# A change to a kernel

A Trainium2 kernel in raw Bass. Each change is traced through the code before it is run; then its result is given, and at the end why.

## The inputs

From the reference program:

~~~python
kernel_name = 'mk_adaln_attn_ffn_d2_seqx_r8_344e35'
~~~

The reference program's inputs, by name, type and shape:

~~~text
x: float32 [8, 128, 128]
cond_1024: float32 [8, 128]
L0_cond_router_W: float32 [256, 8]
L0_cond_router_bias: float32 [8]
L0_cond_w1: float32 [128, 256]
L0_cond_w3: float32 [128, 256]
L0_cond_w2: float32 [256, 128]
L0_cond_W1e: float32 [8, 128, 128]
L0_cond_W2e: float32 [8, 128, 128]
L0_attn_Win_f: float32 [512, 128]
L0_attn_convw_f: float32 [256, 4]
L0_attn_convb_f: float32 [256]
L0_attn_Wx_f: float32 [72, 256]
L0_attn_Wdt_f: float32 [256, 8]
L0_attn_bdt_f: float32 [256]
L0_attn_Alog_f: float32 [256, 32]
L0_attn_Dp_f: float32 [256]
L0_attn_Wout_f: float32 [128, 256]
L0_attn_ln_g_f: float32 [128]
L0_attn_ln_b_f: float32 [128]
L0_attn_Win_b: float32 [512, 128]
L0_attn_convw_b: float32 [256, 4]
L0_attn_convb_b: float32 [256]
L0_attn_Wx_b: float32 [72, 256]
L0_attn_Wdt_b: float32 [256, 8]
L0_attn_bdt_b: float32 [256]
L0_attn_Alog_b: float32 [256, 32]
L0_attn_Dp_b: float32 [256]
L0_attn_Wout_b: float32 [128, 256]
L0_attn_ln_g_b: float32 [128]
L0_attn_ln_b_b: float32 [128]
L0_attn_Wfuse: float32 [128, 256]
L0_attn_bfuse: float32 [128]
L0_cond2_Wx: float32 [128, 128]
L0_cond2_Wh: float32 [128, 128]
L0_cond2_b: float32 [128]
L0_ffn_weight: float32 [128, 128]
L1_cond_Wx: float32 [128, 512]
L1_cond_Wh: float32 [128, 512]
L1_cond_b: float32 [512]
L1_attn_Wr: float32 [128, 128]
L1_attn_Wk: float32 [128, 128]
L1_attn_Wv: float32 [128, 128]
L1_attn_Wo: float32 [128, 128]
L1_attn_decay: float32 [128]
L1_attn_ln_w: float32 [128]
L1_cond2_W1: float32 [128, 128]
L1_cond2_b1: float32 [128]
L1_cond2_W2: float32 [128, 128]
L1_cond2_b2: float32 [128]
L1_ffn_Wr: float32 [128, 8]
L1_ffn_router_bias: float32 [8]
L1_ffn_Wg: float32 [4, 128, 64]
L1_ffn_Wu: float32 [4, 128, 64]
L1_ffn_Wd: float32 [4, 64, 128]
L1_ffn_conv_w: float32 [4, 1, 128]
L1_ffn_conv_b: float32 [128]
~~~

## The kernel

This version passes the check below. Parts that the changes do not touch are left out, as marked.

~~~python
from contextlib import ExitStack
import concourse.bass as bass
from concourse import mybir
F32 = mybir.dt.float32
BF16 = mybir.dt.bfloat16
F16 = mybir.dt.float16
U32 = mybir.dt.uint32
ALU = mybir.AluOpType
ACT = mybir.ActivationFunctionType
AX_X = mybir.AxisListType.X
B, T, D = 8, 128, 128
N = B * T
HALF = N // 2
HB = B // 2
DI, NS, DC, DR = 256, 32, 4, 8
# ... lines 16 to 20 left out
PT = 16
PW, PIECES = PT * B, T // PT
# ... lines 23 to 26 left out
TH = T // 2
# ... lines 28 to 32 left out
def columns(parts):
    at, place = 0, {}
    for name, width in parts:
        place[name] = (at, at + width)
        at += width
    return place, at
# ... lines 39 to 42 left out
PACK1, W1 = columns([(f"{n}_{d}", w) for d in "fb" for n, w in MAMBA]
                    + [("WfT", 2 * D), ("bfuse", 1), ("WxR", D), ("WhR", D), ("bR", 1), ("WqT", D),
                       ("WxL", 4 * D), ("WhL", 4 * D), ("bL", D), ("WrT", D), ("WkT", D), ("WvT", D),
                       ("WoT", D), ("ln_w", 1), ("C1T", D), ("C2T", D), ("cb1", 1), ("cb2", 1),
                       ("fWr", E), ("frb", E), ("Wg", 256), ("Wu", 256), ("Wd", 256), ("fcw", DC), ("fcb", 1)])
CONF, WF = columns([("iota8", E), ("ident", 128), ("mean", 128), ("iotat", T), ("gate_lift", 1)])
CONB, WB = columns([("identb", 128), ("pick8", E * 128), ("less_mid", 3 * NS), ("less_lo", 3 * NS), ("pick46", 128),
                    ("gate_rows", G4 * CHB), ("pickpair", 256), ("pick32", NS * 128)])
def build(nc, pack0, pack1, conf, conb, rows, out):
    ctx = ExitStack()
    with ctx:
# ... lines 54 to 62 left out
        PS = ctx.enter_context(nc.psum_tensor("PS", [128, 8, 512], F32))
        def w(name):
            for src, place in ((p0, PACK0), (p1, PACK1), (cf, CONF), (cb, CONB)):
                if name in place:
                    a, b = place[name]
                    return src[:, a:b]
            raise KeyError(name)
        xT = w("xT")
        condT = w("condT")
        ident = w("ident")
        meanw = w("mean")
# ... lines 74 to 93 left out
        keep = sb("keep", [128, PW])
# ... lines 95 to 98 left out
        WfG = sb("WfG", [128, 2, D])
        bF = sb("bF", [128, 1])
        class Router:
# ... lines 102 to 126 left out
            def dve(self, eng, bias, bank, multiply, consts):
# ... lines 128 to 133 left out
                after(eng.tensor_tensor(self.sel[:, :, :], self.s[:, :, :],
                                        bias.unsqueeze(1).to_broadcast([128, 8, E]), ALU.add))
# ... lines 136 to 145 left out
                iota = w("iota8").unsqueeze(1).unsqueeze(1).to_broadcast([128, 8, 2, E])
                after(eng.tensor_tensor(self.hot[:, :, :, :], iota,
                                        self.idf[:, :, :].unsqueeze(3).to_broadcast([128, 8, 2, E]), ALU.is_equal))
# ... lines 149 to 156 left out
                after(eng.tensor_tensor(self.comb[:, :, :], self.ss[:, :, :],
                                        self.rec[:, :].unsqueeze(2).to_broadcast([128, 8, E]), ALU.mult))
                after(eng.tensor_tensor(self.mask[:, :, :], self.mask[:, :, :],
                                        self.flag[:, :].unsqueeze(2).to_broadcast([128, 8, E]), ALU.mult))
# ... lines 161 to 205 left out
        Hs = sb("Hs", [128, N])
# ... lines 207 to 221 left out
        spv, spe, spl = (place[:, :].rearrange("p (h t) -> p h t", h=2) for place in (hr, x2, Hs))
# ... lines 223 to 235 left out
        k_yz, k_o, k_sq, k_cen, k_var, k_rstd, k_n, k_fuse, k_x1 = (
            sem("back_" + n) for n in ("yz", "o", "sq", "cen", "var", "rstd", "n", "fuse", "x1"))
# ... lines 238 to 243 left out
        def pos(eng, s, v):
            if v > 0:
                eng.wait_ge(s, v)
        grow = spq[:, 0, :].rearrange("p (n h b) -> p n h b", h=2, b=B)
        f_grow, f_grown = sem("front_edge_decay"), sem("front_edge_decayed")
        def inputs(cf, shift):
            if cf < 2:
                return uin[1][:, cf * HB:(cf + 1) * HB, shift:shift + T]
            return uin[0][:, :, (cf - 2) * TH + shift:(cf - 1) * TH + shift]
        def block_inputs(cf, j):
            if cf < 2:
                return [(slice(0, 128), uin[1][:, cf * HB + j, DC - 1:])]
            return [(slice(i * TH, (i + 1) * TH),
                     uin[0][:, 2 * j + i, DC - 1 + (cf - 2) * TH:DC - 1 + (cf - 1) * TH]) for i in range(2)]
        def half(ap, cb, order="b t"):
            view = ap.rearrange(f"p ({order}) -> p b t", b=B)
            return view[:, :, (cb - 2) * TH:(cb - 1) * TH]
        def firsts(ap, cf):
            return ap.rearrange("p h (b t) -> p h b t", t=T if cf < 2 else TH)[:, :, :, 0]
# ... lines 263 to 268 left out
        def side_pe(eng, m, c):
            cf, cb, stage_b = stages(c, m)
            X = turn_bank(cf, m)
            if cf is not None:
                d = DIRS[cf]
                tag = "fb"[d]
                if m < 2 * DC + 1 and m != DC:
# ... lines 276 to 280 left out
                    elif m == 0:
                        eng.wait_ge(f_part, 3 * cf)
                        pos(eng, k_rstd, 2 * (cf - 2))
# ... lines 284 to 293 left out
                elif m in (15, 17):
# ... lines 295 to 301 left out
                    for b in range(2):
                        for part, tokens in block_inputs(cf, 2 * h + b):
                            mm = eng.matmul(X[part, b * DI:(b + 1) * DI], tokens, w("WinzT_" + tag), start=True,
                                            stop=True, skip_group_check=True)
                    mm.then_inc(f_zp, 1)
                elif m in (10, 11, 19, 20):
# ... lines 308 to 313 left out
                    mm = eng.matmul(X[0:width, :], w(name + tag)[:, h * width:(h + 1) * width], uc[:, cf % 2, h, :],
                                    start=(h == 0), stop=(h == 1), skip_group_check=True)
                    if h:
                        mm.then_inc(f_bc, 1)
                elif m in (21, 22):
                    i = m - 21
                    eng.wait_ge(f_part, 3 * cf + i + 1)
                    eng.matmul(X[0:96, :], w(("less_mid", "less_lo")[i])[0:96, :], bc3[:, cf % 2, :],
                               start=False, stop=True, skip_group_check=True).then_inc(f_sub, 1)
                elif m == 12:
                    eng.wait_ge(f_dtr, cf + 1)
                    for b in range(HB):
                        mm = eng.transpose(X[:, b * NS:(b + 1) * NS], dtr[0:NS, b * 128:(b + 1) * 128],
                                           ident[0:NS, 0:NS])
                    mm.then_inc(f_bt, 1)
                elif m in (27, 28):
                    q = m - 27
                    if q == 0:
                        eng.wait_ge(f_dtu, cf + 1)
                        eng.wait_ge(f_part, 3 * cf + 3)
                        pos(eng, k_rstd, 2 * (cf - 2) + 1)
                    else:
                        eng.wait_ge(f_dT, 2 * cf + 1)
                    for b in range(2):
                        for h in range(2):
                            at = b * DI + h * 128
                            mm = eng.transpose(X[:, at:at + 128],
                                               dtu[:, cf % 2, h, (2 * q + b) * 128:(2 * q + b + 1) * 128], ident)
# ... lines 342 to 353 left out
            if stage_b in (0, 1):
# ... lines 355 to 361 left out
                for b in range(HB):
                    mm = eng.transpose(X[:, b * 128:(b + 1) * 128],
                                       yz[:, b // 2, b % 2 * DI + h * 128:b % 2 * DI + (h + 1) * 128], ident)
# ... lines 365 to 371 left out
            elif stage_b == 3:
                eng.wait_ge(k_sq, cb + 1)
                eng.wait_ge(k_cen, cb + 1)
                eng.matmul(X, meanw, sq[:, :], start=True, stop=True).then_inc(k_var, 1)
            elif stage_b == 6:
                eng.wait_ge(k_rstd, 2 * cb + 1)
                eng.wait_ge(k_n, cb + 1)
                eng.matmul(X, WfG[:, 0, :], ln_f[:, :], start=True, stop=False)
                eng.matmul(X, WfG[:, 1, :], ln_b[:, :, (cb - 2) * TH:(cb - 1) * TH], start=False, stop=True)\
                   .then_inc(k_fuse, 1)
        def side_act(eng, m, c):
            cf, cb, stage_b = stages(c, m)
            X = turn_bank(cf, m)
            if cf is not None:
# ... lines 386 to 388 left out
                elif m in (3, 8):
                    h = (m - 3) // 5
                    eng.wait_ge(f_u, 2 * cf + h + 1)
                    pos(eng, f_z, 2 * cf - 1 + h)
# ... lines 393 to 402 left out
                elif m in (11, 20):
                    which = (m - 11) // 9
                    eng.wait_ge(f_bc, 2 * cf + which + 1)
                    if which == 0:
                        pos(eng, f_dtp, 2 * cf)
                        pos(eng, rows_out, 16 * cf)
                        eng.activation(dtr[:, :], X[0:BD, :], ACT.Copy).then_inc(f_dtr, 1)
                    else:
                        eng.activation(bc3[:, par, :], X[0:96, :], ACT.Copy).then_inc(f_part, 1)
                elif m in (21, 22):
                    eng.wait_ge(f_sub, 2 * cf + m - 20)
                    eng.activation(bc3[:, par, :], X[0:96, :], ACT.Copy).then_inc(f_part, 1)
                elif m == 12:
                    eng.wait_ge(f_bt, cf + 1)
                    pos(eng, s_st, staged(cf - 1))
                    eng.activation(BT[:, par, :, :], X[:, 0:HB * NS].rearrange("p (b n) -> p b n", n=NS), ACT.Copy)\
                       .then_inc(f_bT, 1)
                elif m in (27, 28):
                    q = m - 27
                    eng.wait_ge(f_dt_t, 2 * cf + q + 1)
                    pos(eng, s_st, staged(cf))
                    eng.activation(dtuT[:, 2 * q:2 * q + 2, :], X.rearrange("p (b i) -> p b i", i=DI), ACT.Copy)\
                       .then_inc(f_dT, 1)
                elif m in (13, 14):
                    h = m - 13
                    eng.wait_ge(f_dtp, 2 * cf + h + 1)
                    pos(eng, f_dt, cf)
# ... lines 430 to 439 left out
            if cf is not None and m == 19:
                for h in range(2):
                    eng.wait_ge(f_e, 2 * cf + h + 1)
                    pos(eng, f_dt, cf)
# ... lines 444 to 456 left out
            if stage_b in (0, 1):
# ... lines 458 to 460 left out
                pos(eng, k_n, cb)
                eng.activation(back[h], X, ACT.Copy).then_inc(k_back, 1)
            elif stage_b == 2:
                eng.wait_ge(k_o, cb + 1)
                eng.activation(sq[:, :], X, ACT.Square).then_inc(k_sq, 1)
                eng.activation(cen[:, :], X, ACT.Copy).then_inc(k_cen, 1)
# ... lines 467 to 472 left out
        def steps(eng, m, cf):
# ... lines 474 to 485 left out
            elif m == 25:
# ... lines 487 to 489 left out
                if cf == 3:
                    rates = Aneg[:, DIRS[cf], :].rearrange("p (h n) -> p n h", h=2)
                    eng.tensor_tensor(grow, rates.unsqueeze(3).to_broadcast([128, NS, 2, B]),
                                      firsts(dt_[:, par, :, :], cf).unsqueeze(1).to_broadcast([128, NS, 2, B]),
# ... lines 494 to 500 left out
        def normalise(eng, cb):
# ... lines 502 to 506 left out
            else:
                pos(eng, k_fuse, cb - 2)
# ... lines 509 to 515 left out
        def side_dve(eng, m, c):
# ... lines 517 to 531 left out
            if stage_b == 7:
                eng.wait_ge(k_fuse, cb - 1)
                eng.scalar_tensor_tensor(half(x1[:, :], cb, "t b"),
                                         PS[:, XB, :].rearrange("p (b t) -> p b t", t=TH), bF[:, 0:1],
                                         half(xT, cb), ALU.add, ALU.add).then_inc(k_x1, 1)
# ... lines 537 to 572 left out
        def moe_pool(eng):
# ... lines 574 to 592 left out
            for d, tag in enumerate("fb"):
                taps = w("taps_" + tag).rearrange("p (k i) -> p k i", i=DI)
                did(eng.tensor_tensor(taps, taps, w("WinuT_" + tag).unsqueeze(1).to_broadcast([128, DC, DI]),
# ... lines 596 to 600 left out
                for h in range(2):
                    did(eng.tensor_scalar(diagD[:, d, h, :], ident, col("Dp", d, h), 0.5, ALU.mult, ALU.mult))
# ... lines 603 to 605 left out
            for d, tag in enumerate("fb"):
                did(eng.tensor_scalar(WfG[:, d, :], w("WfT")[:, d * 128:(d + 1) * 128], col("ln_g", d, 0), None,
# ... lines 608 to 612 left out
            for th in range(2):
                if th:
# ... lines 615 to 627 left out
                    did(eng.tensor_scalar(w("Wd"), w("Wd"), 0.5, None, ALU.mult))
# ... lines 629 to 637 left out
        def moe_pe(eng):
            eng.wait_ge(pads, 1)
            eng.wait_ge(f_cond, 1)
            eng.matmul(PS[:, 0, 0:8 * E], ones[:, :], cw[:, :, :], start=True, stop=False,
                       skip_group_check=True)
            for t in range(8):
                mm = eng.matmul(PS[:, 0, t * E:(t + 1) * E], xT[:, t * 128:(t + 1) * 128], w("RWx"),
                                start=False, stop=True, skip_group_check=True)
            mm.then_inc(r0.logits, 1)
            def accumulate(j):
# ... lines 648 to 650 left out
                eng.matmul(PS[:, 6 + th, :], wt, mS[:, j % 2, :], start=(j == first[th]),
                           stop=(j == last[th]), skip_group_check=True).then_inc(m_acc, 1)
            def prepare(j):
                if j == PREP:
# ... lines 655 to 657 left out
                    eng.matmul(PS[:, 1, 0:B], w("C1T"), condT, start=True, stop=True, skip_group_check=True)
                    for i in range(2):
                        mm = eng.matmul(PS[:, 1, 16:17], w("WfT")[:, i * 128:(i + 1) * 128], col("ln_b", i, 0),
                                        start=(i == 0), stop=(i == 1), skip_group_check=True)
                    mm.then_inc(prep_pe, 1)
                elif j == PREP + 2:
                    eng.wait_ge(prep_dve, 2)
                    eng.wait_ge(prep_act, 8)
                    eng.matmul(PS[:, 1, 24:25], ones[:, :], asum[:, :], start=True, stop=True,
                               skip_group_check=True)
                    eng.wait_ge(prep_c2h, 1)
                    eng.matmul(PS[:, 1, 8:8 + B], w("C2T"), c2h[:, :], start=True, stop=True,
                               skip_group_check=True).then_inc(prep_pe, 1)
# ... lines 671 to 697 left out
        def moe_act(eng):
            def prepare(j):
# ... lines 700 to 718 left out
                elif j == PREP + 3:
# ... lines 720 to 723 left out
                    eng.activation(qscale[:, :], PS[:, 1, 24:25], ACT.Copy, scale=1.0 / (D * D))\
# ... lines 725 to 736 left out
        def moe_dve(eng):
# ... lines 738 to 784 left out
            eng.tensor_tensor(cw[:, :, :], condT.unsqueeze(2).to_broadcast([128, B, E]),
                              w("RWt").unsqueeze(1).to_broadcast([128, B, E]), ALU.mult).then_inc(f_cond, 1)
# ... lines 787 to 838 left out
        def lasts(ap):
            return ap.rearrange("p h (b t) -> p h b t", t=TH)[:, :, :, TH - 1]
# ... lines 841 to 862 left out
        def preload_rnn(eng, c):
            if c == 0:
                eng.wait_ge(k_x1, 1)
                eng.matmul(PS[:, XB, 0:2 * CHB], w("WxR"), x1[:, 0:2 * CHB], start=True, stop=False,
                           skip_group_check=True)
# ... lines 868 to 875 left out
            if c >= NCH // 2:
                eng.wait_ge(k_x1, 5)
            eng.matmul(rnn_bank(c), w("WxR"), x1[:, c * CHB:(c + 1) * CHB], start=True, stop=False,
                       skip_group_check=True)
        def rnn_step(eng, t):
# ... lines 881 to 883 left out
            eng.matmul(rnn_bank(c)[:, s * B:(s + 1) * B], w("WhR"), hr[:, (t - 1) * B:t * B] if t else condT,
                       start=False, stop=True, skip_group_check=True).then_inc(r_mm, 1)
# ... lines 886 to 890 left out
        def ternary(eng, c):
# ... lines 892 to 894 left out
            eng.matmul(ternary_bank(c), wq[:, :], hr[:, c * CHB:(c + 1) * CHB], start=(c > 0), stop=True,
                       skip_group_check=True).then_inc(r_ffn, 1)
# ... lines 897 to 902 left out
        def preload_bias(eng, c):
# ... lines 904 to 906 left out
            eng.matmul(gates(c), bL3[0:BR, :], w("gate_rows")[0:BR, :], start=True, stop=False,
                       skip_group_check=True)
        def preload_gate(eng, c, g):
            eng.matmul(gates(c).rearrange("p (s g b) -> p s g b", g=G4, b=B)[:, :, g, :],
                       WxLs[:, g * 128:(g + 1) * 128],
                       x2[:, c * CHB:(c + 1) * CHB].rearrange("p (s b) -> p s b", b=B), start=False,
                       stop=False, skip_group_check=True)
        def lstm_step(eng, t):
# ... lines 915 to 917 left out
            if t == 0:
                for g in range(G4):
                    mm = eng.matmul(into(g), WhLs[:, g * 128:(g + 1) * 128], H0[:, :], start=False,
                                    stop=True, skip_group_check=True)
            else:
                for part, ready, weights in ((0, l_hi, (0, 1, 2)), (1, l_lo, (0, 1))):
                    eng.wait_ge(ready, t)
                    for i in weights:
                        for g in range(G4):
                            mm = eng.matmul(into(g), Wh3[:, i, g * 128:(g + 1) * 128],
                                            hp[:, (t - 1) % 2, part, :], start=False, stop=True,
                                            skip_group_check=True)
            mm.then_inc(l_mm, 1)
        with nc.Block() as block:
            @block.sync
            def _(eng):
# ... lines 934 to 937 left out
                def fetch(g):
# ... lines 939 to 941 left out
                    if g in driven:
                        i = driven.index(g)
                        pos(eng, s_dbu, i - BROWS + 1)
                        eng.dma_start(Brow[:, i % BROWS, :], rows[c % 2, n, :].partition_broadcast(128))\
                           .then_inc(b_in[i % BROWS], 16)
                    if g in lent:
                        j = lent.index(g)
                        pos(eng, s_hp, j - CROWS + 1)
# ... lines 950 to 957 left out
            def _(eng):
                moe_pe(eng)
                def spread_c(g):
# ... lines 961 to 964 left out
                    pos(eng, s_hv, i)
                    eng.matmul(PS[:, CB, :], pick32[0:96, n * 128:(n + 1) * 128], bc3[:, c % 2, :],
                               start=True, stop=True).then_inc(s_c, 1)
                def add_y(g):
                    c, n = divmod(g, NS)
                    if n == 0:
                        pos(eng, k_yz, 2 * c)
                        eng.wait_ge(f_z, 2 * c + 2)
                    product_done(eng, g)
                    for q in range(2):
                        for b in range(2):
                            for h in range(2):
                                at = b * DI + h * 128
                                mm = eng.matmul(PS[:, YB[q], at:at + 128],
                                                hC[g % RING][:, h, (2 * q + b) * 128:(2 * q + b + 1) * 128], ident,
                                                start=(n == 0 and at == 0), stop=(n == NS - 1), is_transpose=True,
                                                skip_group_check=True)
                        mm.then_inc(s_y, 1)
                def add_u(c, q):
                    for b in range(2):
                        for h in range(2):
                            at = b * DI + h * 128
                            eng.matmul(PS[:, YB[q], at:at + 128],
                                       uc[:, c % 2, h, (2 * q + b) * 128:(2 * q + b + 1) * 128], diagD[:, DIRS[c], h, :],
                                       start=False, stop=False, skip_group_check=True)
                def turn(g):
                    c, n = divmod(g, NS)
                    j = turned.index(g)
                    pos(eng, s_h, g - 1)
                    for b in range(HB):
                        eng.wait_ge(s_st, 2 * j + b // 2 + 1)
                        for h in range(2):
                            mm = eng.matmul(PS[:, AB[g % 2] + h, b * 128:(b + 1) * 128],
                                            stage[(2 * j + b // 2) % 4][:, b % 2, h * 128:(h + 1) * 128], ident,
                                            start=(b == 0), stop=True, is_transpose=True, skip_group_check=True)
                    if c == 3:
                        eng.wait_ge(s_carry, n // 16 + 1)
                        for h in range(2):
                            mm = eng.matmul(PS[:, AB[g % 2] + h, :].rearrange("p (b t) -> p b t", t=TH)[:, :, 0], ident,
                                            grow[:, n, h, :], start=False, stop=True, skip_group_check=True)
# ... lines 1005 to 1037 left out
            def _(eng):
                moe_act(eng)
                def decay(g, h):
# ... lines 1041 to 1043 left out
                    pos(eng, s_h, g - 2 if g in turned else g - 1)
# ... lines 1045 to 1047 left out
                def scale_b(g):
# ... lines 1049 to 1055 left out
                    pos(eng, s_tu, j - 1)
# ... lines 1057 to 1075 left out
            def _(eng):
                moe_pool(eng)
                def drive(g):
# ... lines 1079 to 1083 left out
                    pos(eng, s_h, g - 2)
                    dr = eng.tensor_tensor(dBu[g % RING], dtu[:, c % 2, :, :],
                                           Brow[:, i % BROWS, :].unsqueeze(1).to_broadcast([128, 2, HALF]), ALU.mult)
# ... lines 1087 to 1101 left out
                    eng.tensor_tensor(grow[:, part, :, :], grow[:, part, :, :], edge[:, part, :, :], ALU.mult)\
                       .then_inc(s_carry, 1)
                def product(g):
                    j = lent.index(g)
                    eng.wait_ge(s_h, g + 1)
                    eng.wait_ge(c_in[j % CROWS], 16 * (j // CROWS + 1))
                    pos(eng, s_y, 2 * (g - 2))
                    eng.tensor_tensor(hC[g % RING], hst[g % RING],
                                      Crow[:, j % CROWS, :].unsqueeze(1).to_broadcast([128, 2, HALF]), ALU.mult)\
                       .then_inc(s_hp, 1)
                drive(0)
                drive(1)
                for g in range(ALL):
                    c, m = divmod(g, NS)
                    if g + 2 in driven:
                        drive(g + 2)
                    if c == 2 and m or (c, m) == (3, 0):
                        keep_edge(g - 1)
                    if g in lent:
                        product(g)
                    if (c, m) in ((2, 28), (3, 1)):
                        carry(c - 2)
                    side_pool(eng, m, c)
            @block.vector
            def _(eng):
                moe_dve(eng)
                def product(g):
                    i = kept.index(g)
                    eng.wait_ge(s_h, g + 1)
                    eng.wait_ge(s_c, i + 1)
                    pos(eng, s_y, 2 * (g - 2))
                    eng.tensor_tensor(hC[g % RING], hst[g % RING],
                                      PS[:, CB, :].unsqueeze(1).to_broadcast([128, 2, HALF]), ALU.mult)\
                       .then_inc(s_hv, 1)
                def scan(g):
                    eng.wait_ge(s_da, 2 * g + 2)
                    drive_done(eng, g)
                    product_done(eng, g - RING)
                    if 2 * NS <= g - RING < 3 * NS:
                        eng.wait_ge(s_edge, g - RING - 2 * NS + 1)
                    bank = flat(PS[:, AB[g % 2]:AB[g % 2] + 2, :])
                    a, b = (flat(dBu[g % RING]), bank) if g in turned else (bank, flat(dBu[g % RING]))
                    eng.tensor_tensor_scan(flat(hst[g % RING]), a, b, 0.0, ALU.mult, ALU.add).then_inc(s_h, 1)
                for g in range(ALL):
                    c, m = divmod(g, NS)
                    scan(g)
                    if g - 1 in kept:
                        product(g - 1)
                    if m == 1 and c:
                        gated(eng, c - 1)
                    side_dve(eng, m, c)
                    if (c, m) == (3, 27):
                        add_ternary(eng, 0)
                if ALL - 1 in kept:
# ... lines 1156 to 1162 stand in the diff
        res = sb("res", [128, N])
        def pair(name, shape, dt=F32):
            return [sb(f"{name}{i}", shape, dt) for i in range(2)]
        rr, kk, kv, kvs, cum, st, yy, sq2, rb, at, cva, cvb, m46, m7 = (
            pair("tail_" + n, [128, PW]) for n in (
                "r", "k", "kv", "kvs", "cum", "state", "y", "sq", "rstd", "attn", "conv", "tap", "pass", "relu"))
        var, lf, rs, nt, nu = (pair("tail_" + n, [128, 1]) for n in ("var", "lf", "rs", "nt", "nu"))
        tl, s2, sel2, top8, ha, hb, hs, cb2_, rest2 = (
            pair("tail_" + n, [128, E]) for n in ("tl", "s2", "sel", "top", "ha", "hb", "hs", "comb", "rest"))
        idx8 = pair("tail_idx", [128, 8], U32)
        idf2, den2 = pair("tail_idf", [128, 2]), pair("tail_den", [128, 1])
        parts2 = pair("tail_parts", [128, 3 * E], BF16)
        gT2 = pair("tail_gT", [3 * E, PW], BF16)
        tg, m1_, m3_ = (pair("tail_" + n, [128, 2 * PW]) for n in ("tg", "gu", "gated"))
        t_kv, t_r, t_k, t_v, t_kvs, t_car, t_cum, t_st, t_yy, t_sq, t_ms, t_n, t_y0, t_o, t_rb, t_at, t_x3, t_vv = (
            sem("tail_" + n) for n in ("kv_mm", "r", "k", "kv", "kvs", "carry", "cum", "state", "y", "sq", "ms",
                                       "newton", "guess", "wo", "rb", "attn", "x3", "v"))
        t_lg, t_tl, t_rt, t_tr, t_gT, t_gu, t_tg, t_m1, t_m2, t_pick, t_m3, t_acc, t_cv, t_pass, t_sum, t_res = (
            sem("tail_" + n) for n in ("logits", "tl", "route", "turned", "gT", "gu", "tg", "m1", "m2", "pick", "m3",
                                       "acc", "conv", "pass", "sum", "res"))
        t_dn, t_pass46, v_pad = sem("tail_den"), sem("tail_pass46"), sem("v_pad")
        stored = sem("stored")
        AB4, AB5, AB6, AB7 = (PS[:, i, :] for i in (4, 5, 6, 7))
        NEWTON, ROUTE = 11, 13
        def last_pe(eng, t):
            cb = PASSES - 1
            if t in (1, 2):
                h = t - 1
                eng.wait_ge(k_yz, 2 * cb + 2)
                for b in range(HB):
                    mm = eng.transpose(PS[:, (7, 0)[h], b * 128:(b + 1) * 128],
                                       yz[:, b // 2, b % 2 * DI + h * 128:b % 2 * DI + (h + 1) * 128], ident)
                mm.then_inc(k_turn, 1)
            elif 3 <= t < 11:
                j, h = divmod(t - 3, 2)
                at = slice(j * 128, (j + 1) * 128)
                eng.wait_ge(k_back, 2 * cb + h + 1)
                mm = eng.matmul(PS[:, 1, at], WoC[:, DIRS[cb], h, :], back[h][:, at], start=(t == 3), stop=(h == 1),
                                skip_group_check=True)
                if t == 10:
                    mm.then_inc(k_o, 1)
            elif 13 <= t < 17:
                at = slice((t - 13) * 128, (t - 12) * 128)
                eng.wait_ge(k_sq, cb + 1)
                mm = eng.matmul(PS[:, 7, at], meanw, sq[:, at], start=(t == 13), stop=True, skip_group_check=True)
                if t == 16:
                    mm.then_inc(k_var, 1)
            elif 20 <= t < 28:
                j, i = divmod(t - 20, 2)
                at = slice(j * 128, (j + 1) * 128)
                eng.wait_ge(k_n, cb + 1)
                mm = eng.matmul(PS[:, 6, at], WfG[:, i, :],
                                ln_b[:, 2 * j:2 * j + 2, TH:] if i else ln_f[:, at], start=(t == 20), stop=(i == 1),
                                skip_group_check=True)
                if t == 27:
                    mm.then_inc(k_fuse, 1)
        def last_act(eng, t):
            cb = PASSES - 1
            if t in (1, 2):
                h = t - 1
                eng.wait_ge(k_turn, 2 * cb + h + 1)
                eng.wait_ge(k_n, cb)
                eng.activation(back[h], PS[:, (7, 0)[h], :], ACT.Copy).then_inc(k_back, 1)
            elif t == 11:
                eng.wait_ge(k_o, cb + 1)
                eng.activation(sq[:, :], PS[:, 1, :], ACT.Square).then_inc(k_sq, 1)
            elif t == 12:
                eng.activation(cen[:, :], PS[:, 1, :], ACT.Copy).then_inc(k_cen, 1)
            elif t == 17:
                eng.wait_ge(k_var, cb + 1)
                eng.preload_act_table_set("natural_log_exp_and_others")
                eng.activation(sd[:, :], PS[:, 7, :], ACT.Ln, bias=eps[:, 0:1]).then_inc(k_rstd, 1)
                eng.wait_ge(k_rstd, 2 * cb + 1)
                eng.activation(sd[:, :], sd[:, :], ACT.Exp, scale=-0.5).then_inc(k_rstd, 1)
                eng.preload_act_table_set("exp_and_others")
        def last_dve(eng, t):
            cb = PASSES - 1
            if t == 0:
                gated(eng, cb)
            elif 28 <= t < 32:
                j = t - 28
                eng.wait_ge(k_fuse, 2)
                eng.scalar_tensor_tensor(half(x1[:, :], cb, "t b")[:, 2 * j:2 * j + 2, :],
                                         PS[:, 6, j * 128:(j + 1) * 128].rearrange("p (b t) -> p b t", t=TH),
                                         bF[:, 0:1], half(xT, cb)[:, 2 * j:2 * j + 2, :], ALU.add, ALU.add)\
                   .then_inc(k_x1, 1)
        def tail_at(part, eng, t):
            for p in range(PIECES):
                k = t - PT * (p + 1)
                if 0 <= k < TAIL:
                    part(eng, p, k)
        def bt(ap):
            return ap.rearrange("p (b t) -> p b t", t=PT)
        def tb(ap):
            return ap.rearrange("p (t b) -> p b t", b=B)
# ... lines 1258 to 1286 stand in the diff
            elif 19 <= k < 23:
                q = k - 19
                pos(eng, t_res, p)
                wt = w("Wg" if q < 2 else "Wu")[:, q % 2 * 128:(q % 2 + 1) * 128]
                mm = eng.matmul(AB7[:, q * PW:(q + 1) * PW], wt, vp[:, V], start=True, stop=True, skip_group_check=True)
                if q == 3:
                    mm.then_inc(t_gu, 1)
# ... lines 1294 to 1300 stand in the diff
                                         w("pick46")[0:3 * E, :], w("pick8")[0:3 * E, 7 * 128:8 * 128])):
# ... lines 1302 to 1320 stand in the diff
                eng.activation(sq2[i][:, :], yy[i][:, :], ACT.Square).then_inc(t_sq, 1)
            elif k == 11:
# ... lines 1323 to 1338 stand in the diff
            tail_dve_slot(eng, p, k)
            if p == PIECES - 1:
                tail_chain(eng, p, k)
        def tail_dve_slot(eng, p, k):
            i = p % 2
            V = slice(PAD + p * PW, PAD + (p + 1) * PW)
            def newton(n, ins):
                ins.then_inc(t_n, 1)
                eng.wait_ge(t_n, NEWTON * p + n)
            def route(n, ins):
# ... lines 1349 to 1355 stand in the diff
                eng.wait_ge(t_kvs, p + 1)
                if p:
                    eng.tensor_tensor(bt(kvs[i][:, :])[:, :, 0:1], bt(kvs[i][:, :])[:, :, 0:1],
                                      bt(cum[1 - i][:, :])[:, :, PT - 1:PT], ALU.add).then_inc(t_car, 1)
            elif k == 5:
                pos(eng, t_car, p)
                eng.tensor_tensor_scan(cum[i][:, :], keep[:, :], kvs[i][:, :], 0.0, ALU.mult, ALU.add)\
# ... lines 1363 to 1368 stand in the diff
                eng.wait_ge(t_ms, p + 1)
                newton(1, eng.tensor_scalar(var[i][:, :], AB4[:, 128:129], 4e-6, None, ALU.add))
                newton(2, eng.tensor_copy(lf[i][:, :], var[i][:, :].bitcast(U32)))
            elif k in (11, 12, 13):
                n = 3 * (k - 11) + 2
                eng.wait_ge(t_y0, p + 1)
                newton(n + 1, eng.scalar_tensor_tensor(nt[i][:, :], rs[i][:, :], var[i][:, 0:1], rs[i][:, :],
# ... lines 1376 to 1428 stand in the diff
        def tail_chain(eng, p, k):
            i, S = p % 2, slice(p * PW, (p + 1) * PW)
            V = slice(PAD + p * PW, PAD + (p + 1) * PW)
            ts = slice(p * PT, (p + 1) * PT)
            if k == 3:
                eng.wait_ge(t_v, p + 1)
                eng.tensor_tensor(bt(kvs[i][:, :]), tb(kv[i][:, :]),
                                  dinv[:, ts].unsqueeze(1).to_broadcast([128, B, PT]), ALU.mult).then_inc(t_kvs, 1)
            elif k == 6:
# ... lines 1438 to 1451 stand in the diff
                eng.wait_ge(t_pass, p + 1)
                eng.wait_ge(t_sum, 2 * p + 1)
                eng.tensor_tensor(cva[i][:, :], cva[i][:, :], m7[i][:, :], ALU.add).then_inc(t_sum, 1)
        def tail_pool(eng, p, k):
            i, S = p % 2, slice(p * PW, (p + 1) * PW)
            a0 = PACK1["fcw"][0]
            if p == 0 and k == 1:
# ... lines 1459 to 1465 stand in the diff
                    n += 1
                    ins.then_inc(t_cv, 1)
                    eng.wait_ge(t_cv, n)
                def tap(dst, q, second):
                    src, by = vp[:, p * PW + q * B:(p + 1) * PW + q * B], p1[:, a0 + q:a0 + q + 1]
                    if second is None:
                        return eng.tensor_scalar(dst[i][:, :], src, by, None, ALU.mult)
                    return eng.tensor_scalar(dst[i][:, :], src, by, second, ALU.mult, ALU.add)
                eng.wait_ge(v_pad, 1)
                eng.wait_ge(t_vv, p + 1)
                did(tap(cva, 0, w("fcb")))
                for q in range(1, DC):
                    did(tap(cvb, q, None))
                    did(eng.tensor_tensor(cva[i][:, :], cva[i][:, :], cvb[i][:, :], ALU.add))
                did(eng.tensor_tensor(cva[i][:, :], cva[i][:, :], x3[:, S], ALU.add))
        with nc.Block() as block:
            @block.tensor
            def _(eng):
                for c in range(LAG, NCH + LAG):
                    for s in range(CH):
                        t = (c - LAG) * CH + s
                        if t:
                            lstm_step(eng, t)
                        else:
                            preload_rnn(eng, LAG)
                        if c < NCH:
                            rnn_step(eng, c * CH + s)
                        if c <= NCH:
                            if s == 0:
                                ternary(eng, c - 1)
                            elif s == 1:
                                preload_bias(eng, c - 1)
                            elif s <= G4 + 1:
                                preload_gate(eng, c - 1, s - 2)
                        if s == CH - 2 and c + 1 < NCH:
                            preload_rnn(eng, c + 1)
                        last_pe(eng, t)
                        tail_at(tail_pe, eng, t)
                for t in range(T, T + AFTER):
                    tail_at(tail_pe, eng, t)
            @block.scalar
            def _(eng):
                for c in range(LAG, NCH + LAG):
                    for s in range(CH):
                        t = (c - LAG) * CH + s
                        eng.wait_ge(l_mm, t + 1)
                        if t >= 2:
                            eng.wait_ge(l_h, t - 1)
                        eng.activation(gt[:, t % 2, 0:G4, :],
                                       PS[:, LB[c % 2], s * G4 * B:(s + 1) * G4 * B]
                                       .rearrange("p (g b) -> p g b", b=B), ACT.Tanh, scale=1.0 / LIFT)\
                           .then_inc(l_g, 1)
                        if c < NCH:
# ... lines 1519 to 1523 left out
                for t in range(T, T + AFTER):
                    tail_at(tail_act, eng, t)
            @block.vector
            def _(eng):
                eng.memset(gt[:, 0, 4, :], 0.0).then_inc(l_c, 1)
                for c in range(LAG, NCH + LAG):
                    for s in range(CH):
# ... lines 1531 to 1546 left out
                        eng.tensor_tensor(Hs[:, t * B:(t + 1) * B], oo[:, :], tc[:, :], ALU.mult)\
# ... lines 1548 to 1550 left out
                        eng.tensor_tensor(hp[:, t % 2, 1, :], Hs[:, t * B:(t + 1) * B], hp[:, t % 2, 0, :],
# ... lines 1552 to 1556 left out
                for t in range(T, T + AFTER):
                    tail_at(tail_dve, eng, t)
            @block.gpsimd
            def _(eng):
                for t in range(T + AFTER):
# ... lines 1562 to 1565 left out
            def _(eng):
                for p in range(PIECES):
                    eng.wait_ge(t_res, p + 1)
                    eng.dma_start(out[:, p * PW:(p + 1) * PW], res[:, p * PW:(p + 1) * PW]).then_inc(stored, 16)
                eng.wait_ge(stored, 16 * PIECES)
def kernel(**inputs):
# ... lines 1572 to 1614 left out
    m1.update({
# ... lines 1616 to 1619 left out
        "WrT": x["L1_attn_Wr"].T, "WkT": x["L1_attn_Wk"].T, "WvT": x["L1_attn_Wv"].T, "WoT": x["L1_attn_Wo"].T,
# ... lines 1621 to 1624 left out
        "Wd": blocks(x["L1_ffn_Wd"].reshape(256, D)), "fcw": x["L1_ffn_conv_w"].reshape(DC, D).T,
# ... lines 1626 to 1629 left out
    mf = {"ident": eye, "mean": np.full((128, 128), 1.0 / 128, np.float32),
# ... lines 1631 to 1654 left out
~~~

## The check

Each version is built for the chip and then run in the instruction-level simulator with its race detector on. The run must end, and the outputs must be finite and agree with the reference within bounds. A version can fail by a data race, a semaphore race, a deadlock, NaN or inf, wrong values, a read of memory that it has not written, or a refusal by the build. The simulator fills memory that was never written with NaN and refuses most reads of bytes that still belong to an earlier tile.

## Change 1, to the kernel above

~~~diff
--- before.py
+++ after.py
@@ -1156,7 +1156,7 @@
                     product(ALL - 1)
         scopes.pop().close()
         scopes.pop().close()
-        TAIL, AFTER = 33, 33
+        TAIL, AFTER = 32, 32
         PAD = (DC - 1) * B
         x3 = sb("x3", [128, N])
         vp = sb("vp", [128, PAD + N])
@@ -1258,29 +1258,26 @@
         def tail_pe(eng, p, k):
             i, S = p % 2, slice(p * PW, (p + 1) * PW)
             V = slice(PAD + p * PW, PAD + (p + 1) * PW)
-            if k in (0, 1, 2):
+            if k in (0, 1, 3):
+                q = (0, 1, None, 2)[k]
                 if k == 0:
                     eng.wait_ge(l_h, (p + 1) * PT)
+                elif k == 3:
                     pos(eng, t_at, p)
-                elif k == 1:
-                    eng.wait_ge(t_r, p + 1)
-                else:
-                    eng.wait_ge(t_k, p + 1)
-                eng.matmul(AB5[:, k * PW:(k + 1) * PW], w(("WrT", "WkT", "WvT")[k]), Hs[:, S], start=True, stop=True,
-                           skip_group_check=True).then_inc(t_kv, 1)
+                eng.matmul(AB5[:, (1, 2, 0)[q] * PW:((1, 2, 0)[q] + 1) * PW], w(("WkT", "WvT", "WrT")[q]), Hs[:, S],
+                           start=True, stop=True, skip_group_check=True).then_inc(t_kv, 1)
             elif k == 9:
                 eng.wait_ge(t_sq, p + 1)
-                pos(eng, t_gT, p)
                 eng.matmul(AB4[:, 128:129], sq2[i][:, :], meanw[:, 0:1], start=True, stop=True,
                            skip_group_check=True).then_inc(t_ms, 1)
             elif k == 13:
-                eng.wait_ge(t_v, p + 1)
+                eng.wait_ge(t_r, p + 1)
                 eng.matmul(AB5[:, 0:PW], w("WoT"), yy[i][:, :], start=True, stop=True, skip_group_check=True)
             elif k == 14:
                 eng.wait_ge(t_n, NEWTON * (p + 1))
-                eng.matmul(AB5[:, PW:2 * PW], rs[i][:, :].to_broadcast([128, 128]), ident, start=True, stop=True,
+                eng.matmul(AB5[:, 3 * PW:4 * PW], rs[i][:, :].to_broadcast([128, 128]), ident, start=True, stop=True,
                            skip_group_check=True).then_inc(t_o, 1)
-            elif k == 17:
+            elif k == 18:
                 eng.wait_ge(t_vv, p + 1)
                 eng.matmul(AB4[:, 136:136 + E], vp[:, V], w("fWr"), start=True, stop=True, skip_group_check=True)\
                    .then_inc(t_lg, 1)
@@ -1294,7 +1291,7 @@
             elif k == 25:
                 eng.wait_ge(t_rt, ROUTE * (p + 1))
                 eng.transpose(PS[0:3 * E, 4, 192:256].bitcast(BF16), parts2[i][:, :], w("identb")).then_inc(t_tr, 1)
-            elif k == 26:
+            elif k == 27:
                 eng.wait_ge(t_gT, p + 1)
                 pos(eng, t_pass, p)
                 for q, sel in enumerate((w("pickpair")[0:3 * E, 0:128], w("pickpair")[0:3 * E, 128:256],
@@ -1302,19 +1299,20 @@
                     mm = eng.matmul(AB6[:, q * PW:(q + 1) * PW], sel, gT2[i][:, :], start=True, stop=True,
                                     skip_group_check=True)
                 mm.then_inc(t_pick, 1)
-            elif k == 31:
+            elif k in (29, 30):
+                q = k - 29
                 eng.wait_ge(t_m3, p + 1)
-                for q in range(2):
-                    mm = eng.matmul(AB7[:, 0:PW], w("Wd")[:, q * 128:(q + 1) * 128], m3_[i][:, q * PW:(q + 1) * PW],
-                                    start=(q == 0), stop=(q == 1), skip_group_check=True)
-                mm.then_inc(t_acc, 1)
+                mm = eng.matmul(AB7[:, 0:PW], w("Wd")[:, q * 128:(q + 1) * 128], m3_[i][:, q * PW:(q + 1) * PW],
+                                start=(q == 0), stop=(q == 1), skip_group_check=True)
+                if q:
+                    mm.then_inc(t_acc, 1)
         def tail_act(eng, p, k):
             i = p % 2
-            if k == 0:
-                eng.wait_ge(t_kv, 3 * p + 1)
+            if k == 4:
+                eng.wait_ge(t_kv, 3 * p + 3)
                 eng.activation(rr[i][:, :], AB5[:, 0:PW], ACT.Tanh, scale=0.5 / LIFT).then_inc(t_r, 1)
             elif k == 1:
-                eng.wait_ge(t_kv, 3 * p + 2)
+                eng.wait_ge(t_kv, 3 * p + 1)
                 eng.activation(kk[i][:, :], AB5[:, PW:2 * PW], ACT.Copy, scale=1.0 / (LIFT * LIFT)).then_inc(t_k, 1)
             elif k == 8:
                 eng.wait_ge(t_yy, p + 1)
@@ -1323,16 +1321,16 @@
                 eng.wait_ge(t_n, NEWTON * p + 2)
                 eng.activation(rs[i][:, :], lf[i][:, :], ACT.Exp, scale=-0.5 * LN2 / 2 ** 23, bias=eps[:, 1:2])\
                    .then_inc(t_y0, 1)
-            elif k == 14:
+            elif k == 15:
                 eng.wait_ge(t_o, p + 1)
-                eng.activation(rb[i][:, :], AB5[:, PW:2 * PW], ACT.Copy).then_inc(t_rb, 1)
-            elif k == 17:
+                eng.activation(rb[i][:, :], AB5[:, 3 * PW:4 * PW], ACT.Copy).then_inc(t_rb, 1)
+            elif k == 19:
                 eng.wait_ge(t_lg, p + 1)
                 eng.activation(tl[i][:, :], AB4[:, 136:136 + E], ACT.Tanh, scale=0.5).then_inc(t_tl, 1)
-            elif k == 22:
+            elif k == 23:
                 eng.wait_ge(t_gu, p + 1)
                 eng.activation(tg[i][:, :], AB7[:, 0:2 * PW], ACT.Tanh, scale=0.5).then_inc(t_tg, 1)
-            elif k == 25:
+            elif k == 26:
                 eng.wait_ge(t_tr, p + 1)
                 eng.activation(gT2[i][:, :], PS[0:3 * E, 4, 192:256].bitcast(BF16), ACT.Copy).then_inc(t_gT, 1)
         def tail_dve(eng, p, k):
@@ -1349,7 +1347,7 @@
                 ins.then_inc(t_rt, 1)
                 eng.wait_ge(t_rt, ROUTE * p + n)
             if k == 2:
-                eng.wait_ge(t_kv, 3 * p + 3)
+                eng.wait_ge(t_kv, 3 * p + 2)
                 eng.wait_ge(t_k, p + 1)
                 eng.tensor_tensor(kv[i][:, :], kk[i][:, :], AB5[:, 2 * PW:3 * PW], ALU.mult).then_inc(t_v, 1)
             elif k == 4:
@@ -1363,6 +1361,7 @@
                    .then_inc(t_cum, 1)
             elif k == 7:
                 eng.wait_ge(t_st, p + 1)
+                eng.wait_ge(t_r, p + 1)
                 eng.scalar_tensor_tensor(tb(yy[i][:, :]), tb(rr[i][:, :]), 1.0, bt(st[i][:, :]), ALU.add, ALU.mult)\
                    .then_inc(t_yy, 1)
             elif k == 10:
@@ -1376,53 +1375,53 @@
                                                        ALU.mult, ALU.mult))
                 newton(n + 2, eng.tensor_scalar(nu[i][:, :], nt[i][:, :], -0.5, 1.5, ALU.mult, ALU.add))
                 newton(n + 3, eng.tensor_tensor(rs[i][:, :], rs[i][:, :], nu[i][:, :], ALU.mult))
-            elif k == 14:
+            elif k == 15:
                 eng.wait_ge(t_rb, p + 1)
                 eng.tensor_tensor(at[i][:, :], rb[i][:, :], AB5[:, 0:PW], ALU.mult).then_inc(t_at, 1)
-            elif k == 17:
+            elif k == 19:
                 eng.wait_ge(t_tl, p + 1)
                 route(1, eng.tensor_scalar(s2[i][:, :], tl[i][:, :], 1.0, None, ALU.add))
                 route(2, eng.tensor_tensor(sel2[i][:, :], s2[i][:, :], bias2[:, :], ALU.add))
-            elif k == 18:
+            elif k == 20:
                 route(3, eng.max(top8[i][:, :], sel2[i][:, :]))
                 route(4, eng.max_index(idx8[i][:, :], top8[i][:, :], sel2[i][:, :]))
-            elif k == 19:
+            elif k == 21:
                 route(5, eng.tensor_copy(idf2[i][:, :], idx8[i][:, 0:2]))
                 for h, dst in enumerate((ha[i], hb[i])):
                     route(6 + h, eng.scalar_tensor_tensor(dst[:, :], w("iota8"), idf2[i][:, h:h + 1], s2[i][:, :],
                                                           ALU.is_equal, ALU.mult))
-            elif k == 20:
+            elif k == 22:
                 route(8, eng.tensor_tensor(hs[i][:, :], ha[i][:, :], hb[i][:, :], ALU.add))
                 route(9, eng.tensor_reduce(den2[i][:, :], hs[i][:, :], AX_X, ALU.add))
                 eng.tensor_scalar(den2[i][:, :], den2[i][:, :], 2e-9, None, ALU.add).then_inc(t_dn, 1)
-            elif k == 21:
+            elif k == 23:
                 eng.wait_ge(t_dn, 3 * p + 1)
                 eng.reciprocal(den2[i][:, :], den2[i][:, :]).then_inc(t_dn, 1)
                 eng.wait_ge(t_dn, 3 * p + 2)
                 eng.tensor_scalar(cb2_[i][:, :], hs[i][:, :], den2[i][:, 0:1], None, ALU.mult).then_inc(t_dn, 1)
                 eng.wait_ge(t_dn, 3 * p + 3)
                 route(10, eng.tensor_copy(parts2[i][:, 0:E], cb2_[i][:, :]))
-            elif k == 22:
+            elif k == 24:
                 route(11, eng.tensor_tensor(rest2[i][:, :], cb2_[i][:, :], parts2[i][:, 0:E], ALU.subtract))
                 route(12, eng.tensor_copy(parts2[i][:, E:2 * E], rest2[i][:, :]))
                 route(13, eng.tensor_tensor(parts2[i][:, 2 * E:], rest2[i][:, :], parts2[i][:, E:2 * E],
                                             ALU.subtract))
-            elif k == 24:
+            elif k == 25:
                 eng.wait_ge(t_tg, p + 1)
                 eng.scalar_tensor_tensor(m1_[i][:, :], tg[i][:, :], 1.0, AB7[:, 0:2 * PW], ALU.add, ALU.mult)\
                    .then_inc(t_m1, 1)
-            elif k == 27:
+            elif k == 26:
                 eng.wait_ge(t_m1, p + 1)
                 eng.tensor_tensor(m1_[i][:, :], m1_[i][:, :], AB7[:, 2 * PW:], ALU.mult).then_inc(t_m2, 1)
-            elif k == 30:
+            elif k == 28:
                 eng.wait_ge(t_m2, p + 1)
                 eng.wait_ge(t_pick, p + 1)
                 eng.tensor_tensor(m3_[i][:, :], m1_[i][:, :], AB6[:, 0:2 * PW], ALU.mult).then_inc(t_m3, 1)
-            elif k == 31:
+            elif k == 29:
                 eng.tensor_tensor(m46[i][:, :], vp[:, V], AB6[:, 2 * PW:3 * PW], ALU.mult).then_inc(t_pass46, 1)
                 eng.scalar_tensor_tensor(m7[i][:, :], vp[:, V], 0.0, AB6[:, 3 * PW:], ALU.max, ALU.mult)\
                    .then_inc(t_pass, 1)
-            elif k == 32:
+            elif k == 31:
                 eng.wait_ge(t_sum, 2 * p + 2)
                 eng.wait_ge(t_acc, p + 1)
                 eng.tensor_tensor(res[:, p * PW:(p + 1) * PW], cva[i][:, :], AB7[:, 0:PW], ALU.add).then_inc(t_res, 1)
@@ -1438,14 +1437,14 @@
                 eng.wait_ge(t_cum, p + 1)
                 eng.tensor_tensor(bt(st[i][:, :]), bt(cum[i][:, :]),
                                   dscale[:, ts].unsqueeze(1).to_broadcast([128, B, PT]), ALU.mult).then_inc(t_st, 1)
-            elif k == 15:
+            elif k == 16:
                 eng.wait_ge(t_at, p + 1)
                 eng.tensor_tensor(x3[:, S], x2[:, S], at[i][:, :], ALU.add).then_inc(t_x3, 1)
                 eng.wait_ge(t_x3, p + 1)
                 eng.tensor_tensor(vp[:, V].rearrange("p (t b) -> p t b", b=B),
                                   x3[:, S].rearrange("p (t b) -> p t b", b=B),
                                   g1[:, :].unsqueeze(1).to_broadcast([128, PT, B]), ALU.mult).then_inc(t_vv, 1)
-            elif k == 31:
+            elif k == 30:
                 eng.wait_ge(t_cv, 2 * DC * (p + 1))
                 eng.wait_ge(t_pass46, p + 1)
                 eng.tensor_tensor(cva[i][:, :], cva[i][:, :], m46[i][:, :], ALU.add).then_inc(t_sum, 1)
@@ -1459,7 +1458,7 @@
                 eng.memset(vp[:, 0:PAD], 0.0).then_inc(v_pad, 1)
             if p < PIECES - 1:
                 tail_chain(eng, p, k)
-            if k == 17:
+            if k == 18:
                 n = 8 * p
                 def did(ins):
                     nonlocal n
~~~

### Trace

1. Inventory, in diff order.
- `TAIL, AFTER`: 33 to 32.
- PE k=0,1,3: order is now Wk, Wv, Wr, into AB5 columns 128:256, 256:384, 0:128. The waits on `t_r` and `t_k` go, and `t_at` moves to k=3.
- PE k=9: the wait on `t_gT` goes (AB4).
- PE k=13 waits `t_r` instead of `t_v`. PE k=14 writes AB5 384:512.
- Logits move to k=18, picks to 27. Wd is split over 29 and 30 (AB7).
- ACT: r moves to k=4, k is at 1 with a new count, rb to 15, tl to 19, tg to 23, gT to 26.
- DVE: kv has a new count, k=7 waits `t_r`, and the route and expert slots shift. Chain slots are 16 and 30, Pool conv is 18.

2. Slots. `tail_at` gives k = t-16(p+1). Piece 7 has k=31 at t=159, and the loop `range(T, T + AFTER)` ends at 159. The highest k used is 31, so nothing falls off the end. Piece p at k shares a slot with piece p+1 at k-16.

3. Counts of `t_kv`. Piece 0 gives 1, 2, 3 at k=0,1,3; piece 3 gives 10, 11, 12; piece 7 gives 22, 23, 24. ACT k waits `3p+1` (Wk), DVE kv waits `3p+2` (Wv), and ACT r waits `3p+3` (Wr). Each name meets its own matmul, and no k in 16..31 increments `t_kv`.

4. Bytes of AB5.
- Columns 0:128: Wr waits `pos(eng, t_at, p)`, so the previous attn read is over. Wo at k=13 waits `t_r >= p+1`.
- 128:256: the previous read feeds `t_k`, then `t_v`, `t_kvs`, `t_cum`, `t_st`, `t_yy`, `t_sq`, which PE k=9 waited for.
- 256:384: its read raises `t_v`, on the same chain.
- 384:512: the rb read raises `t_rb`, then `t_at`, which k=3 waits for before the next k=14.
No byte is overwritten early. The width is 4*128 = 512 fp32, exactly one bank.

5. Is the same bank accessed by two engines at once? PE at k=0 writes AB5 128:256 and raises `t_kv` to 3p+1. PE at k=1 then writes 256:384. The removed lines were `elif k == 1: eng.wait_ge(t_r, p + 1)` and `else: eng.wait_ge(t_k, p + 1)`. ACT at k=1 waits only for `3 * p + 1` and reads AB5 128:256. For p=0, ACT is released at `t_kv`=1, and the matmul that makes it 2 waits for nothing from that activation.

6. Could the LSTM recurrence order them? `lstm_step(t)` waits `l_hi`/`l_lo`, which stem from earlier slots. ACT waits `l_mm >= t+1`, raised by that same `lstm_step(t)`. Both side instructions of slot t come after it, so neither precedes the other. For piece 7, at t=129, no recurrence runs. The ACT read and the PE write are unordered in one bank, on the same 128 partitions. The Trainium skill (PSUM) states that TensorE and ScalarE on one bank and quadrant collide even at disjoint columns, with an error rather than a stall.

7. The same test at k=0. PE for piece p+1 at k=0 waits only `l_h >= 16(p+2)`. Piece p at k=15, one slot earlier, has ACT reading AB5 384:512 and DVE reading 0:128. Whether `l_h` covers the DVE slot depends on omitted lines. No printed wait on `t_rb` or `t_at` stands before this write; the old code had `pos(eng, t_at, p)` there. This supports step 5 but is not needed for it.

8. AB4. PE for piece p at k=25 transposes into 192:256. In the same slot piece p+1 at k=9 writes column 128, now waiting only `t_sq`. ACT copies 192:256 at piece p's k=26, waiting `t_tr`. The deleted `pos(eng, t_gT, p)` was the order between that copy and the later write. DVE at piece p+1's k=10 reads AB4 column 128 in the same slot as ACT's k=26 copy: two readers on one bank, waiting on `t_ms` and `t_tr` respectively. The bytes are disjoint; the bank is not protected.

9. AB7. PE k=19..22 waits `t_res >= p`; tg waits `t_gu`; m1 waits `t_tg`; m2 waits `t_m1`; m3 waits `t_m2`. Wd at 29 waits `t_m3` and k=30 closes the sum. `res` waits `t_acc`. Opening at q=0 and closing at q=1 has no other AB7 matmul between them (piece p+1 is at k=13,14 on AB5). The bank is exclusive.

10. AB6. Picks at 27 wait `t_gT >= p+1` and `t_pass >= p`. m3 at DVE 28 waits `t_pick`; m46 and m7 follow at 29 on the same engine. Ordered.

11. Cycles. DVE 28 needs PE 27, which needs ACT 26, which needs PE 25, which needs DVE 24. PE 29 needs DVE 28; DVE 31 needs PE 30 and `t_sum` 2p+2, made in slot 30 by Pool, or for piece 7 by DVE after its slot body. DVE 15 needs ACT 15, then PE 14, then DVE 13. PE 18 needs the chain of slot 16, then DVE 15. All edges point to earlier work, so no deadlock appears.

12. r. DVE k=7 reads `rr`, and the new `eng.wait_ge(t_r, p + 1)` guards it. Conv at Pool 18 waits `t_vv`, raised at slot 16. `cva` reuse by p+2 comes behind `t_at` of p+2, after DVE k=31 of p. Values stay the same arithmetic.

13. Weighing. Bytes, counts and progress hold. The unordered bank sharing in AB5 (slot k=1, every piece) and AB4 (k=26 beside k=9 and 10) is new, because the removed waits on `t_r`, `t_k` and `t_gT` kept one engine at a time in those banks. AB5 at piece 0 is met first. The remaining doubt is whether the detector judges PSUM by bank or by bytes; by bytes alone this version would pass. The forecast is a PSUM bank conflict.

Verdict before the run: it fails with a data race (chance of passing: 35 in 100).

### Result

The version failed with a data race.

~~~text
PsumBankConflict: PSUM bank conflict (core 0): Activation READ(PS) and the earlier PE WRITE(PS) both use PSUM bank 5, partitions 0-31, and nothing orders them: the earlier instruction is PE instruction #2313 and engine Activation is only synchronized with PE instructions through #2311.
Prior Instruction I-6402 :  PE Matmult out=[dt.float32@PS_set+2816:[[4096, 128], [1, 128]]] in=[dt.float32@Hs_set:[[1024, 128], [1, 128]], dt.float32@p1_set+6962:[[8266, 128], [1, 128]]] start_tensor_calc=True stop_tensor_calc=True tile_size=(128, 128) tile_position=(0, 0)  update:S[tail_kv_mm]++1
Current Instruction I-9579 : ACT Activation wait:S[tail_kv_mm]>=1 out=[dt.float32@tail_k0_set:[[128, 128], [1, 128]]] in=[dt.float32@PS_set+2688:[[4096, 128], [1, 128]], 0, 0.000000003725290298461914, 0] func=ActivationFunctionType.Copy  update:S[tail_k]++1
~~~

## Trying a fix

Step 5: offset 2816 is Wv, PE #2313, in bank 5; the `t_k` read at 2688 is synchronized only through #2311. The repair tried here orders every AB5 handover, including step 7's `t_at` and Wr behind `t_v`, and AB4's `t_gT` from step 8.

~~~diff
--- before.py
+++ after.py
@@ -1263,10 +1263,12 @@
                 if k == 0:
                     eng.wait_ge(l_h, (p + 1) * PT)
+                    pos(eng, t_at, p)
                 elif k == 3:
-                    pos(eng, t_at, p)
+                    eng.wait_ge(t_v, p + 1)
                 eng.matmul(AB5[:, (1, 2, 0)[q] * PW:((1, 2, 0)[q] + 1) * PW], w(("WkT", "WvT", "WrT")[q]), Hs[:, S],
                            start=True, stop=True, skip_group_check=True).then_inc(t_kv, 1)
-            elif k == 9:
+            elif k == 10:
                 eng.wait_ge(t_sq, p + 1)
+                pos(eng, t_gT, p)
                 eng.matmul(AB4[:, 128:129], sq2[i][:, :], meanw[:, 0:1], start=True, stop=True,
                            skip_group_check=True).then_inc(t_ms, 1)
@@ -1313,5 +1315,5 @@
                 eng.activation(rr[i][:, :], AB5[:, 0:PW], ACT.Tanh, scale=0.5 / LIFT).then_inc(t_r, 1)
             elif k == 1:
-                eng.wait_ge(t_kv, 3 * p + 1)
+                eng.wait_ge(t_kv, 3 * p + 2)
                 eng.activation(kk[i][:, :], AB5[:, PW:2 * PW], ACT.Copy, scale=1.0 / (LIFT * LIFT)).then_inc(t_k, 1)
             elif k == 8:
~~~

The `t_k` read now follows Wv, the kv read follows `t_k`, and Wr follows `t_v`; `t_at` guards the next piece. The mean matmul moves to k=10 because at k=9 a wait on `t_gT` would block the `lstm_step` whose `l_mm` releases ACT's slot for k=26. DVE k=10 then waits on PE and ACT of its own slot. Left-out slot order is the remaining risk, likely small. Chance of passing: 87 in 100.

The patched version passed the check.

The run confirms the four edits together; none was run alone, nor was the patched version run on a chip. The patch cures the fault by real order, on AB5 and AB4. It gives up the overlap of the `t_k` copy with Wv, restores the `t_at` and `t_gT` waits that the change had moved or removed, and puts the mean matmul one slot later. The forecast's word on left-out slot order was a guess.

## Why change 1 failed

Before the change, the waits on `t_r` and `t_k` made the AB5 bank alternate between PE and ACT, `pos(eng, t_at, p)` at k=0 kept the next piece out, and `t_gT` guarded AB4.

The deciding rule is in the Trainium skill's PSUM page: two engines on one bank and quadrant collide even at disjoint columns. That page reports error 1004 and wrong read data when they overlap, so a chip would be exposed too (not run).

The trace in hindsight. The forecast was right. Step 5 decided it, and step 6 excluded the recurrence as an order. The result settles step 13's doubt: between two engines the check works by PSUM bank and 32-partition quadrant, not bytes. Step 7 rested partly on left-out lines for `l_h`; the patched version restores `pos(eng, t_at, p)` at k=0. Step 8's sharing of AB4 was not reported by the failing run; the patched version orders it with `pos(eng, t_gT, p)` at k=10. Step 13 is too wide in naming k=9 beside k=26: while the recurrence runs, ACT's `eng.wait_ge(l_mm, t + 1)` in the slot of k=26 waits for an `lstm_step` that PE issues after the k=9 write of the slot before, if the left-out tail call follows that wait. So that write is unordered with the copy only for piece 7, while the ACT and DVE reads at k=26 and k=10 have no order in the printed lines.

To carry over. When matmuls sharing a PSUM bank are reordered and the waits between them dropped, check every reader against the next PE write, and against reads by another engine, in the same bank and 32-partition quadrant, not only in its own columns. A count that proves the reader's data is ready does not hold off the following matmul.
